# A change to a kernel

A Trainium2 kernel in raw Bass. Each change is traced through the code before it is run; then its result is given, and at the end why.

## The inputs

From the reference program:

~~~python
kernel_name = 'mk_perceiver_d2_seqx_r2_d7f2dc'
~~~

The reference program's inputs, by name, type and shape:

~~~text
x: float32 [1, 512, 512]
ctx_1024: float32 [1, 8192, 512]
mask_S2_ik0: int32 [8192]
L0_xattn_qkv_w: float32 [1536, 512]
L0_xattn_proj_w: float32 [512, 512]
L0_xattn_proj_b: float32 [512]
L0_attn_sin: float32 [2048, 32]
L0_attn_cos: float32 [2048, 32]
L0_attn_decay: float32 [16, 2, 1]
L0_attn_Wq: float32 [512, 512]
L0_attn_Wv: float32 [512, 512]
L0_attn_Wo: float32 [512, 512]
L0_attn_Wg: float32 [512, 512]
L0_attn_ln_g: float32 [512]
L0_attn_ln_b: float32 [512]
L0_ffn_w_gate: float32 [1536, 512]
L0_ffn_w_up: float32 [1536, 512]
L0_ffn_w_down: float32 [512, 1536]
L1_xattn_Wq: float32 [512, 512]
L1_xattn_Wkv: float32 [64, 512]
L1_xattn_Wc: float32 [512, 512]
L1_attn_W_in: float32 [2320, 512]
L1_attn_conv_w: float32 [1280, 4]
L1_attn_conv_b: float32 [1280]
L1_attn_dt_bias: float32 [16]
L1_attn_A_log: float32 [16]
L1_attn_D: float32 [16]
L1_attn_norm_w: float32 [1024]
L1_attn_W_out: float32 [512, 1024]
L1_ffn_w1: float32 [2048, 512]
L1_ffn_conv_w: float32 [2048, 1, 3]
L1_ffn_conv_b: float32 [2048]
L1_ffn_w2: float32 [512, 2048]
~~~

## The kernel

This version passes the check below. Parts that the changes do not touch are left out, as marked.

~~~python
from contextlib import ExitStack
import concourse.bass as bass
from concourse import mybir
F32 = mybir.dt.float32
F16 = mybir.dt.float16
BF16 = mybir.dt.bfloat16
I32 = mybir.dt.int32
U32 = mybir.dt.uint32
ALU = mybir.AluOpType
ACT = mybir.ActivationFunctionType
AX = mybir.AxisListType
RMAX = bass.bass_isa.ReduceOp.max
RADD = bass.bass_isa.ReduceOp.add
P = 128
D = 512
DT = D // P
N = 512
NT = N // P
# ... lines 19 to 24 left out
ROUND = 12582912.0
FF0 = 1536
F0T = FF0 // P
# ... lines 28 to 80 left out
def perceiver_kernel(nc, a, out, stages=6):
    ctx = ExitStack()
    with ctx:
# ... lines 84 to 87 left out
        X = sb("X", [P, NT, D], F32)
        XN = sb("XN", [P, NT, D], F32)
        XT = sb("XT", [P, DT, N], F32)
        IDENT = sb("IDENT", [P, P], F32)
# ... lines 92 to 102 left out
        EPSC = sb("EPSC", [P, 1], F32)
        STATS = sb("STATS", [P, NT, 6], F32)
        MV = sb("MV", [P, NT, 2], F32)
        STD = sb("STD", [P, NT], F32)
        RSTD = sb("RSTD", [P, NT], F32)
        COLS = sb("COLS", [P, 64], F32)
        SM = sb("SM", [P, 64], F32)
        arena = sb("arena", [P, 178 * 256], F32)
        PS = ctx.enter_context(nc.psum_tensor("PS", [P, 8, 512], F32))
        def view(at, shape, dt=F32):
# ... lines 113 to 141 left out
        x_done = sem("x_done")
        out_psum = sem("out_psum")
        ln_stats = sem("ln_stats")
        ln_var = sem("ln_var")
        ln_std = sem("ln_std")
        ln_rstd = sem("ln_rstd")
        ln_xn = sem("ln_xn")
        xt_psum = sem("xt_psum")
        xt_ready = sem("xt_ready")
        dve_order = sem("dve_order")
        settled = sem("settled")
        act_order = sem("act_order")
# ... lines 154 to 187 stand in the diff
                act.copy(XT[:, c, :], PS[:, c, :]).then_inc(xt_ready, 1)
        class Order:
            def __init__(self, eng, s):
                self.eng, self.s, self.n = eng, s, 0
            def add(self, n):
                self.n += n
# ... lines 194 to 200 left out
            def wait(self):
                self.eng.wait_ge(self.s, self.n)
# ... lines 203 to 211 left out
        RUNMAX = view(168 * K, [N])
        COLMAX = view(170 * K, [N])
        WQ = view(0, [DT, D])
        WK = view(8 * K, [DT, D])
        WQK = view(16 * K, [DT, D])
        WVT = XN
        PROJT = XT
        O = view(0, [NT, D])
        Z = view(8 * K, [DT, D])
        BIAS = view(16 * K, [D])
        s0_wqk_psum = sem("s0_wqk_psum")
        s0_wqk = sem("s0_wqk")
# ... lines 224 to 245 left out
        s0_z = sem("s0_z")
# ... lines 247 to 252 left out
        def s0_sp(sp):
# ... lines 254 to 262 left out
            sp.dma_start(WVT[:, :, :], a["wvT0"].rearrange("(t p) c -> p t c", p=P)).then_inc(w_in[0], 16)
            sp.dma_start(PROJT[:, :, :], a["projT0"].rearrange("(t p) c -> p t c", p=P)).then_inc(w_in[0], 16)
# ... lines 265 to 296 left out
        def s0_pool(pool, link):
            with pool.Fori(0, PAIRS) as i:
                for b in range(2):
# ... lines 300 to 303 left out
                    pool.tensor_scalar(CHI[:, b], CR[:, b], 1.0, 0.0, ALU.mult, ALU.add).then_inc(s0_hi, 1)
                    pool.wait_ge(s0_hi, c + 1 + AHEAD_SPLIT)
                    pool.tensor_tensor(CLO[:, b], CR[:, b], CHI[:, b], ALU.subtract).then_inc(s0_lo, 1)
# ... lines 307 to 310 left out
            with pool.Fori(0, PAIRS) as i:
                for b in range(2):
                    c = i * 2 + b
                    for j in range(CH):
                        pool.tensor_tensor(ST[:, c * CH + j, :], ST[:, c * CH + j, :], COLMAX,
                                           ALU.subtract).then_inc(s0_shift, 1)
# ... lines 317 to 320 left out
                            settle(pool)
# ... lines 322 to 328 stand in the diff
            transpose_x_act(act, 0)
# ... lines 330 to 338 left out
            with act.Fori(0, PAIRS) as i:
                for b in range(2):
                    c = i * 2 + b
                    for j in range(CH):
# ... lines 343 to 347 left out
                        settle(act)
# ... lines 349 to 359 stand in the diff
                dve.wait_ge(s0_q_hi, c + 1)
                dve.scalar_tensor_tensor(out=QLO[:, c, :], in0=PS[:, c, :], scalar=Q_SCALE, in1=QHI[:, c, :],
                                         op0=ALU.mult, op1=ALU.subtract).then_inc(s0_q_lo, 1)
# ... lines 363 to 372 left out
            with dve.Fori(0, PAIRS) as i:
                for b in range(2):
# ... lines 375 to 379 left out
                    for j in range(CH):
                        k = c * CH + j
                        dve.wait_ge(s0_c_hi, k + 1 + AHEAD_TILES)
                        dve.scalar_tensor_tensor(out=CLO[:, b, j, :], in0=CR[:, b, j, :],
                                                 scalar=MASKC[:, b, j:j + 1], in1=CHI[:, b, j, :],
                                                 op0=ALU.mult, op1=ALU.subtract).then_inc(s0_c_lo, 1)
                        dve.wait_ge(s0_p_hi, k + 1)
                        dve.wait_ge(s0_pv, k + 2)
                        dve.tensor_tensor(PLO[:, j, :], ST[:, k, :], PHI[:, j, :],
                                          ALU.subtract).then_inc(s0_p_lo, 1)
                        dve.wait_ge(s0_sum, k + 1)
                        dve.tensor_tensor(PSUMS, PSUMS, ST[:, k, :], ALU.add).then_inc(s0_sum, 1)
            dve.wait_ge(pe_marks, PE_MARK["s0_den"])
            link(dve.reciprocal(COLS[:, 0:NT], PS[:, 4, 0:NT]))
            for t in range(NT):
                dve.tensor_scalar(O[:, t, :], PS[:, t, :], COLS[:, t:t + 1], None, ALU.mult).then_inc(s0_o, 1)
            for p in range(4):
                requantise(dve, link, p)
            dve.wait_ge(bias_in, 16)
# ... lines 399 to 406 stand in the diff
                for d in range(DT):
# ... lines 408 to 414 stand in the diff
                for c in range(DT):
                    ins = pe.matmul(PS[:, e, :], WQK[:, c, e * P:(e + 1) * P], XT[:, c, :],
# ... lines 417 to 460 left out
            pe.wait_ge(w_in[0], 64)
# ... lines 462 to 476 stand in the diff
        Y = view(58 * K, [DT, N])
# ... lines 478 to 489 left out
        def s1_loads(sp):
            for n, name in enumerate(("WvT", "WqT", "WgT", "WoT")):
                sp.dma_start(RW[:, n], a[name].rearrange("(t p) c -> p t c", p=P)).then_inc(w_in[1], 16)
            for dst, name in ((LAM, "lam"), (LNG, "lng"), (LNB, "lnb")):
                sp.dma_start(dst, a[name]).then_inc(w_in[1], 16)
        def s1_pool(pool, link):
            scale_pieces(pool, 0, 10)
# ... lines 497 to 506 stand in the diff
                    act.wait_ge(raw_in[r % 2], 16 * (r // 2 + 1))
# ... lines 508 to 517 left out
            for e in range(DT):
                act.wait_ge(s1_cent, e + 1)
                act.activation(SQ[:, e, :], Y[:, e, :], ACT.Square).then_inc(s1_sq, 1)
# ... lines 521 to 527 stand in the diff
                dve.wait_ge(s1_proj, 3 * e + 1)
                dve.tensor_tensor_scan(STATE[:, e, :], LAM[:, e:e + 1].to_broadcast([P, N]), PS[:, (3 * e) % 8, :],
                                       0.0, ALU.mult, ALU.add).then_inc(s1_state, 1)
                dve.wait_ge(s1_state, e + 1)
                dve.wait_ge(s1_proj, 3 * e + 2)
                dve.tensor_tensor(Y[:, e, :], PS[:, (3 * e + 1) % 8, :], STATE[:, e, :],
# ... lines 534 to 537 left out
            for e in range(DT):
                dve.tensor_tensor(Y[:, e, :], Y[:, e, :], PS[:, 4, :], ALU.subtract).then_inc(s1_cent, 1)
            dve.wait_ge(act_marks, ACT_MARK["s1_std"])
            dve.reciprocal(RSTDB, RSTDB).then_inc(dve_marks, 1)
            dve.wait_ge(dve_marks, DVE_MARK["s1_rstd"])
            dve.wait_ge(s1_gate, DT)
            for e in range(DT):
                link(dve.scalar_tensor_tensor(out=Y[:, e, :], in0=Y[:, e, :], scalar=LNG[:, e:e + 1], in1=RSTDB,
                                              op0=ALU.mult, op1=ALU.mult))
                dve.scalar_tensor_tensor(out=Y[:, e, :], in0=Y[:, e, :], scalar=LNB[:, e:e + 1], in1=GATE[:, e, :],
                                         op0=ALU.add, op1=ALU.mult).then_inc(s1_mod, 1)
            requantise(dve, link, 9)
            dve.wait_ge(pool_marks, POOL_MARK["s1_wall"])
            link(dve.tensor_reduce(W_MEAN[:, :], COLS[:, 56:64].rearrange("p (w n) -> p w n", w=2), AX.X, ALU.add))
            link(dve.tensor_scalar(W_MEAN[:, :], W_MEAN[:, :], 1.0 / (FF1 * D), 1e-5, ALU.mult, ALU.max))
# ... lines 553 to 563 stand in the diff
                    g = 3 * e + n
# ... lines 565 to 570 stand in the diff
            pe.wait_ge(s1_y, DT)
            pe.wait_ge(s1_gate, DT)
            for e in range(DT):
                ins = pe.matmul(PS[:, 4, :], MEANW[:, :], Y[:, e, :], start=(e == 0), stop=(e == DT - 1))
# ... lines 575 to 578 left out
            ins.then_inc(pe_marks, 1)
# ... lines 580 to 586 stand in the diff
        GT = view(24 * K, [F0T, N])
        SG = view(48 * K, [F0T, N])
        PIECE = FF0
        PIECES = 3 * F0T * D // PIECE
# ... lines 591 to 594 left out
        FW = view(106 * K, [3, F0T * D])
# ... lines 596 to 598 left out
        DNW = FW[:, 2].rearrange("p (t o) -> p t o", t=F0T)
        TILE_MAG = view(105 * K, [2, F0T])
        SLICES = 3
        PER = F0T // SLICES
        AM = COLS[:, 8:13]
# ... lines 604 to 612 left out
        s2_mag = sem("s2_mag")
        s2_tmag = sem("s2_tmag")
# ... lines 615 to 632 left out
        def requantise(dve, link, p):
            if p < PIECES:
# ... lines 635 to 638 left out
                dve.reciprocal(BRC[:, p, :], BSC[:, p, :]).then_inc(s2_brc, 1)
# ... lines 640 to 653 left out
        def add_round(act, p):
            act.wait_ge(s2_scaled, p + 1)
            act.activation(FRAW[:, p % 4, :], FRAW[:, p % 4, :], ACT.Copy, bias=ROUND).then_inc(s2_rounded, 1)
        def tiles(v, k):
            return v[:, k * PER:(k + 1) * PER, :]
        def s2_pool(pool, link):
            for n in range(4):
                if n == 1:
                    scale_pieces(pool, 10, PIECES)
                pool.wait_ge(s2_mag, n + 1)
                pool.partition_all_reduce(AR[:, n:n + 1], AM[:, n:n + 1], P, RMAX).then_inc(s2_all, 1)
            pool.wait_ge(s2_scale, 4)
            for k in range(SLICES):
                link(pool.tensor_scalar(tiles(UP, k), tiles(UP, k), RC[:, 3:4], ROUND, ALU.mult, ALU.add))
                pool.tensor_scalar(tiles(UP, k), tiles(UP, k), -ROUND, SC[:, 3:4], ALU.add, ALU.mult).then_inc(s2_up_q, 1)
            pool.wait_ge(s2_mag, 5)
            pool.partition_all_reduce(AR[:, 4:5], AM[:, 4:5], P, RMAX).then_inc(s2_all, 1)
        def take_up(act, start, end):
            for g in range(start, end):
# ... lines 673 to 679 stand in the diff
                act.copy(GT[:, g, :], PS[:, g % 8, :]).then_inc(s2_gt, 1)
# ... lines 681 to 683 left out
            for k in range(SLICES):
                act.activation(tiles(GT, k), tiles(GT, k), ACT.Copy, scale=RC[:, 1:2], bias=ROUND).then_inc(s2_gt_r, 1)
            take_up(act, 0, 3)
            for k in range(SLICES):
                act.wait_ge(s2_gt_q, k + 1)
                act.activation(tiles(SG, k), tiles(GT, k), ACT.Sigmoid).then_inc(s2_sg, 1)
                take_up(act, 3 + k, 4 + k)
            for k in range(SLICES):
                act.wait_ge(s2_sg, k + 1)
                act.activation(tiles(SG, k), tiles(SG, k), ACT.Copy, scale=65536.0, bias=ROUND).then_inc(s2_sg_r, 1)
                take_up(act, 6 + k, 7 + k)
            take_up(act, 9, F0T)
            act.wait_ge(s2_scale, 3)
            for k in range(SLICES):
                act.activation(tiles(GT, k), tiles(GT, k), ACT.Copy, scale=RC[:, 2:3], bias=ROUND).then_inc(s2_p_r, 1)
            act.wait_ge(s2_scale, 5)
            for k in range(SLICES):
                act.activation(tiles(GT, k), tiles(GT, k), ACT.Copy, scale=RC[:, 4:5], bias=ROUND).then_inc(s2_h_r, 1)
        def s2_dve(dve, link):
            def scale_of(n, last=None):
                dve.wait_ge(s2_all, n + 1)
                if last is not None:
                    link(dve.tensor_scalar(AR[:, n:n + 1], AR[:, n:n + 1], SC[:, last:last + 1], None, ALU.mult))
                link(dve.tensor_scalar(SC[:, n:n + 1], AR[:, n:n + 1], 1.0 / 32767.0, 1e-12, ALU.mult, ALU.max))
                if last is None:
                    dve.reciprocal(RC[:, n:n + 1], SC[:, n:n + 1]).then_inc(s2_scale, 1)
                else:
                    link(dve.reciprocal(RC[:, n:n + 1], SC[:, n:n + 1]))
# ... lines 712 to 722 stand in the diff
                dve.tensor_scalar(XN[:, t, :], XN[:, t, :], ROUND, SC[:, 0:1], ALU.subtract, ALU.mult).then_inc(ln_xn, 1)
            def tile_magnitude(n, v, g, copied):
                dve.wait_ge(copied, g + 1)
                dve.tensor_reduce(TILE_MAG[:, n, g:g + 1], v[:, g, :], AX.X, ALU.max,
                                  apply_absolute_value=True).then_inc(s2_tmag, 1)
            for g in range(F0T):
# ... lines 729 to 735 stand in the diff
                dve.wait_ge(s2_gt_r, k + 1)
                dve.tensor_scalar(tiles(GT, k), tiles(GT, k), ROUND, SC[:, 1:2], ALU.subtract,
# ... lines 738 to 740 left out
            for k in range(SLICES):
                dve.wait_ge(s2_sg_r, k + 1)
                link(dve.tensor_scalar(tiles(SG, k), tiles(SG, k), ROUND, 65535.0, ALU.subtract, ALU.min))
                link(dve.scalar_tensor_tensor(out=tiles(GT, k), in0=tiles(SG, k), scalar=1.0 / 65536.0, in1=tiles(GT, k),
                                              op0=ALU.mult, op1=ALU.mult))
                dve.tensor_reduce(TILE_MAG[:, 0, k:k + 1], tiles(GT, k), AX.XY, ALU.max,
                                  apply_absolute_value=True).then_inc(s2_tmag, 1)
# ... lines 748 to 759 stand in the diff
                dve.wait_ge(s2_p_r, k + 1)
                dve.wait_ge(s2_up_q, k + 1)
                link(dve.scalar_tensor_tensor(out=tiles(GT, k), in0=tiles(GT, k), scalar=ROUND, in1=tiles(UP, k),
# ... lines 763 to 769 stand in the diff
                dve.wait_ge(s2_h_r, k + 1)
# ... lines 771 to 781 stand in the diff
                    at = n * F0T + g
                    if at >= 8:
                        if at - 8 < F0T:
                            pe.wait_ge(s2_gt, at - 7)
# ... lines 786 to 791 stand in the diff
            pe.wait_ge(s2_w, PIECES)
# ... lines 793 to 802 stand in the diff
        WV1 = view(96 * K, [DT, DH])
# ... lines 804 to 859 left out
        def s3_sp(sp):
# ... lines 861 to 866 left out
            sp.wait_ge(s2_up_psum, F0T)
            with sp.Fori(0, PAIRS) as i:
# ... lines 869 to 872 left out
                sp.wait_ge(x_done, NT * 3)
# ... lines 874 to 876 left out
        def s3_pool(pool, link):
# ... lines 878 to 883 left out
            pool.wait_ge(s2_up_psum, F0T)
            with pool.Fori(0, PAIRS) as i:
                for b in range(2):
# ... lines 887 to 890 left out
                    pool.tensor_scalar(CHI3[:, b], CR3[:, b], 1.0, 0.0, ALU.mult, ALU.add).then_inc(s3_hi, 1)
                    pool.wait_ge(s3_hi, c + 1 + AHEAD_SPLIT)
                    pool.tensor_tensor(CLO3[:, b], CR3[:, b], CHI3[:, b], ALU.subtract).then_inc(s3_lo, 1)
            pool.wait_ge(x_done, NT * 3)
# ... lines 895 to 900 left out
            for u in range(UNITS):
                pool.wait_ge(s3_rs, u + 1)
# ... lines 903 to 909 stand in the diff
                act.copy(QHI3[:, e, :], PS[:, 4 + e, :]).then_inc(s3_q_hi, 1)
                act.wait_ge(s3_q_lo, e + 1)
                act.activation(QS[:, e, :], PS[:, 4 + e, :], ACT.Copy, scale=float(DH) ** -0.5).then_inc(s3_qs, 1)
            for c in range(DT):
                act.wait_ge(s3_memt_psum, c + 1)
                act.copy(MEMT[:, c, :], PS[:, c, :]).then_inc(s3_memt, 1)
            def turn(u):
# ... lines 917 to 920 left out
                act.copy(PTB[:, h % 2, :, t * P:(t + 1) * P],
                         PS[:, 4 + u % 2, :].rearrange("p (m l) -> p m l", m=NT)).then_inc(s3_pt[1], 1)
            for u in range(UNITS + LAG):
                if u < UNITS:
# ... lines 925 to 927 left out
                    act.activation(PB[:, u % 6, :], PS[:, u % 4, :], ACT.Exp, bias=NMAX[:, u:u + 1],
# ... lines 929 to 931 left out
                if u >= LAG + 3 and (u - LAG - 3) % 16 == 15:
                    g = (u - LAG - 3) // 16
                    act.wait_ge(s3_pv, 4 * (g + 1))
                    act.copy(ATTT[:, g, :], PS[:, 6 + g % 2, :]).then_inc(s3_attt, 1)
# ... lines 936 to 942 stand in the diff
            with dve.Fori(0, PAIRS) as i:
# ... lines 944 to 959 left out
                dve.tensor_scalar(TMID, TMID, -1.0, ROUND, ALU.max, ALU.add).then_inc(s3_whole, 1)
                dve.wait_ge(s3_whole, i + 1)
                dve.tensor_scalar(W12B[:, i, :], TMID, ROUND, None, ALU.subtract).then_inc(s3_tern, 1)
            dve.wait_ge(pool_marks, POOL_MARK["s3_iota"])
            link(dve.tensor_copy(FROM_ENDF, FROM_END))
            link(dve.tensor_reduce(BEST, TOPV.rearrange("p c t -> p t c"), AX.X, ALU.max))
            link(dve.tensor_tensor(TOPI, FROM_ENDF, TOPI, ALU.subtract))
            link(dve.tensor_tensor(TOPV, TOPV, BEST.unsqueeze(1).to_broadcast([P, NCH, NT]), ALU.is_equal))
            link(dve.tensor_tensor(TOPI, TOPI, TOPV, ALU.mult))
            link(dve.tensor_reduce(BEST, TOPI.rearrange("p c t -> p t c"), AX.X, ALU.max))
            dve.tensor_scalar(MEMIDX, BEST, -1.0, float(M), ALU.mult, ALU.add).then_inc(dve_marks, 1)
# ... lines 971 to 980 left out
            for u in range(UNITS + LAG):
                if u < UNITS:
                    dve.wait_ge(s3_logits, u + 1)
                    dve.tensor_reduce(NMAX[:, u:u + 1], PS[:, u % 4, :], AX.X, ALU.max,
                                      negate=True).then_inc(s3_nmax, 1)
                if 1 <= u <= UNITS:
                    dve.wait_ge(s3_p, u)
                    dve.reciprocal(RS3[:, u - 1:u], RS3[:, u - 1:u]).then_inc(s3_rs, 1)
# ... lines 989 to 1002 stand in the diff
            pe.wait_ge(s3_q_lo, DT)
# ... lines 1004 to 1021 left out
            for c in range(DT):
                for t in range(NT):
                    ins = pe.transpose(PS[:, c, t * P:(t + 1) * P], MEM[:, t, c * P:(c + 1) * P], IDENT[:, :])
# ... lines 1025 to 1042 left out
            def turn(u):
# ... lines 1044 to 1046 left out
                for m in range(NT):
                    ins = pe.transpose(PS[:, 4 + u % 2, m * P:(m + 1) * P], PB[:, u % 6, m * P:(m + 1) * P],
                                       IDENT[:, :])
# ... lines 1050 to 1067 left out
            for t in range(NT):
                for c in range(DT):
# ... lines 1070 to 1075 stand in the diff
        CV = view(106 * K, [CVT, N])
        ZG = view(127 * K, [NT, SSM_I])
# ... lines 1078 to 1097 left out
        NLA = view(SMALL + 2816, [SSM_H])
# ... lines 1099 to 1129 left out
        def s4_sp(sp):
            sp.wait_ge(x_done, NT * 4)
# ... lines 1132 to 1134 left out
                sp.dma_start(dst, a[name].partition_broadcast(P)).then_inc(small_in, 16)
        def s4_pool(pool, link):
# ... lines 1137 to 1143 stand in the diff
            link(act.activation(DTE, DTE, ACT.Exp, scale=-1.0))
            act.wait_ge(small_in, 6 * 16)
            link(act.activation(ALOG, ALOG, ACT.Exp))
            act.activation(DTE, DTE, ACT.Ln, bias=1.0).then_inc(act_marks, 1)
            for g in range(CVT + 2):
                if g < CVT:
                    act.wait_ge(s4_conv_psum, g + 1)
                    act.copy(XBC[:, g, 3:], PS[:, g % 4, :]).then_inc(s4_conv_in, 1)
# ... lines 1152 to 1158 left out
            for q in range(NT):
# ... lines 1160 to 1163 left out
                for h in range(SSM_H):
                    act.wait_ge(s4_decay_psum, (SSM_H * q + h) // 4 + 1)
                    ins = act.activation(DECAY[:, h, :], PS[:, 4 + h // 4, (h % 4) * P:(h % 4 + 1) * P], ACT.Exp,
                                         bias=NLA[:, h:h + 1])
# ... lines 1168 to 1173 left out
            act.activation(RMS, MS, ACT.Sqrt, scale=1.0 / SSM_I, bias=EPSC[:, 0:1]).then_inc(act_marks, 1)
            for c in range(IT):
                act.wait_ge(s4_yt_psum, c + 1)
                if c == 0:
# ... lines 1178 to 1184 stand in the diff
                              DTB.unsqueeze(1).to_broadcast([P, NT, SSM_H]), ALU.add).then_inc(dve_marks, 1)
            dve.wait_ge(act_marks, ACT_MARK["s4_softplus"])
            link(dve.scalar_tensor_tensor(out=DTV, in0=DTV, scalar=0.0, in1=DTE, op0=ALU.max, op1=ALU.add))
# ... lines 1188 to 1190 left out
            for g in range(CVT):
                dve.wait_ge(s4_conv_in, g + 1)
                link(dve.tensor_scalar(CV[:, g, :], XBC[:, g, 0:N], CONVW[:, g, 0:1], CONVB[:, g:g + 1],
                                       ALU.mult, ALU.add))
                for k in range(1, 4):
                    ins = dve.scalar_tensor_tensor(out=CV[:, g, :], in0=XBC[:, g, k:k + N], scalar=CONVW[:, g, k:k + 1],
                                                   in1=CV[:, g, :], op0=ALU.mult, op1=ALU.add)
# ... lines 1198 to 1203 left out
            for q in range(NT):
# ... lines 1205 to 1210 left out
                dve.tensor_tensor(LA[:, 1, :], LA[:, 2, :], LA[:, 0, :], ALU.subtract).then_inc(s4_la, 1)
# ... lines 1212 to 1226 left out
                link(dve.tensor_tensor(YS[:, q, :], PS[:, 0:2, :].rearrange("p a b -> p (a b)"), YS[:, q, :], ALU.add))
                if q:
# ... lines 1229 to 1231 left out
                    link(dve.tensor_tensor(YS[:, q, :], YS[:, q, :], TMP, ALU.add))
# ... lines 1233 to 1238 left out
                dve.tensor_tensor(HS, HS, PS[:, 6:8, :].rearrange("p a b -> p (a b)"), ALU.add).then_inc(s4_hs, 1)
            dve.wait_ge(act_marks, ACT_MARK["s4_rms"])
            link(dve.reciprocal(RMS, RMS))
# ... lines 1242 to 1255 stand in the diff
            for g in range(CVT):
                if g >= 4:
                    pe.wait_ge(s4_conv_in, g - 3)
                for c in range(DT):
                    ins = pe.matmul(PS[:, g % 4, :], WIN[:, c, SSM_I + g * P:SSM_I + (g + 1) * P], XT[:, c, :],
                                    start=(c == 0), stop=(c == DT - 1))
                ins.then_inc(s4_conv_psum, 1)
            for g in range(2 * NT):
# ... lines 1264 to 1266 left out
                for c in range(DT):
                    ins = pe.matmul(PS[:, 4 + half, :], XT[:, c, t * P:(t + 1) * P],
# ... lines 1269 to 1273 left out
            for q in range(NT):
# ... lines 1275 to 1278 left out
                for c in range(IT):
                    pe.transpose(PS[:, c // 4, (c % 4) * P:(c % 4 + 1) * P], CV[:, c, cols], IDENT[:, :])
# ... lines 1281 to 1284 left out
                for g in range(4):
                    for h in range(4):
                        at = PS[:, 4 + g, h * P:(h + 1) * P]
# ... lines 1288 to 1308 left out
            for c in range(IT):
                if c >= 4:
                    pe.wait_ge(s4_yt, c - 3)
                for t in range(NT):
                    ins = pe.transpose(PS[:, c % 4, t * P:(t + 1) * P], YS[:, t, c * P:(c + 1) * P], IDENT[:, :])
                ins.then_inc(s4_yt_psum, 1)
            pe.wait_ge(s4_yt, IT)
            for t in range(NT):
                for c in range(IT):
# ... lines 1318 to 1323 stand in the diff
        HT = view(89 * K, [F1T, N + 2])
# ... lines 1325 to 1333 left out
        XCL = COLS[:, 0:4]
        XSC = COLS[:, 4:8]
# ... lines 1336 to 1344 left out
        def s5_sp(sp):
            sp.wait_ge(x_done, NT * 5)
            sp.dma_start(FCW, a["fconvw"]).then_inc(w_in[5], 16)
            sp.dma_start(FCB, a["fconvb"]).then_inc(w_in[5], 16)
        def s5_pool(pool, link):
            pool.wait_ge(x_done, NT * 5)
            pool.memset(HT[:, :, 0:1], 0.0)
            pool.memset(HT[:, :, N + 1:N + 2], 0.0).then_inc(pool_marks, 1)
# ... lines 1353 to 1359 stand in the diff
            for g in range(F1T):
                act.wait_ge(s5_conv, g + 1)
                act.activation(CO[:, g, :], CO[:, g, :], ACT.Silu).then_inc(s5_silu, 1)
                act.wait_ge(s5_silu, g + 1)
# ... lines 1364 to 1379 stand in the diff
            dve.tensor_copy(ROWSC, PS[:, 4, :]).then_inc(dve_marks, 1)
# ... lines 1381 to 1383 left out
            def magnitude(g):
                dve.wait_ge(s5_habs, g + 1)
                dve.wait_ge(s5_mag, g + 1)
                dve.tensor_tensor(AMX, HABS[:, g % 2, :], AMX, ALU.max).then_inc(s5_mag, 1)
            for g in range(F1T):
# ... lines 1389 to 1391 left out
                link(dve.tensor_scalar(CO[:, g, :], HT[:, g, 0:N], FCW[:, g, 0:1], FCB[:, g:g + 1], ALU.mult, ALU.add))
                link(dve.scalar_tensor_tensor(out=CO[:, g, :], in0=HT[:, g, 1:N + 1], scalar=FCW[:, g, 1:2],
                                              in1=CO[:, g, :], op0=ALU.mult, op1=ALU.add))
                dve.scalar_tensor_tensor(out=CO[:, g, :], in0=HT[:, g, 2:N + 2], scalar=FCW[:, g, 2:3],
                                         in1=CO[:, g, :], op0=ALU.mult, op1=ALU.add).then_inc(s5_conv, 1)
                if g:
                    magnitude(g - 1)
            magnitude(F1T - 1)
# ... lines 1400 to 1402 left out
            link(dve.reciprocal(HSC, AMB))
            link(dve.tensor_scalar(HSC, HSC, 127.0, None, ALU.mult))
            for g in range(F1T):
                link(dve.tensor_tensor(CO[:, g, :], CO[:, g, :], HSC, ALU.mult))
                dve.tensor_scalar(HQ[:, g, :], CO[:, g, :], ROUND, ROUND, ALU.add, ALU.subtract).then_inc(s5_hq, 1)
            dve.wait_ge(pe_marks, PE_MARK["s5_col_psum"])
            link(dve.tensor_scalar(OSC, PS[:, 4, 0:NT], 1.0 / 127.0, W_MEAN[:, 1:2], ALU.mult, ALU.mult))
            for t in range(NT):
                dve.wait_ge(out_psum, NT * 5 + t + 1)
# ... lines 1412 to 1430 stand in the diff
            pe.wait_ge(dve_marks, DVE_MARK["s5_amb2"])
            for t in range(NT):
# ... lines 1433 to 1435 left out
            for t in range(NT):
# ... lines 1437 to 1439 left out
                ins.then_inc(out_psum, 1)
# ... lines 1441 to 1448 left out
        def _(sp):
            sp.dma_start(X[:, :, :], a["x"].rearrange("(t p) c -> p t c", p=P)).then_inc(x_in, 16)
            for part in SP_PARTS[:stages]:
                part(sp)
            sp.wait_ge(x_done, NT * stages)
            sp.dma_start(out.rearrange("(t p) c -> p t c", p=P), X[:, :, :]).then_inc(out_done, 16)
# ... lines 1455 to 1494 left out
~~~

## The check

Each version is built for the chip and then run in the instruction-level simulator with its race detector on. The run must end, and the outputs must be finite and agree with the reference within bounds. A version can fail by a data race, a semaphore race, a deadlock, NaN or inf, wrong values, a read of memory that it has not written, or a refusal by the build. The simulator fills memory that was never written with NaN and refuses most reads of bytes that still belong to an earlier tile.

## Change 1, to the kernel above

~~~diff
--- before.py
+++ after.py
@@ -154,34 +154,30 @@
         pool_order = sem("pool_order")
         def settle(eng):
             eng.sem_inc(settled, 1)
-        def layernorm_dve(dve, stage, link, finish=True):
-            if stage:
-                dve.wait_ge(x_done, NT * stage)
-            for t in range(NT):
-                dve.bn_stats(STATS[:, t, :], X[:, t, :]).then_inc(ln_stats, 1)
-            dve.wait_ge(ln_stats, NT * (stage + 1))
-            for t in range(NT):
-                dve.bn_aggr(MV[:, t, :], STATS[:, t, :]).then_inc(ln_var, 1)
-            dve.wait_ge(ln_std, stage + 1)
-            dve.reciprocal(RSTD[:, :], STD[:, :]).then_inc(ln_rstd, 1)
-            dve.wait_ge(ln_rstd, stage + 1)
-            for t in range(NT):
-                ins = dve.tensor_scalar(XN[:, t, :], X[:, t, :], MV[:, t, 0:1], RSTD[:, t:t + 1],
-                                        ALU.subtract, ALU.mult)
-                if finish:
-                    ins.then_inc(ln_xn, 1)
-                else:
-                    ins.then_inc(dve_order, 1)
-                    link.add(1)
-        def layernorm_act(act, stage):
-            act.wait_ge(ln_var, NT * (stage + 1))
-            act.activation(STD[:, :], MV[:, :, 1], ACT.Sqrt, bias=EPSC[:, 0:1]).then_inc(ln_std, 1)
-        def transpose_x_pe(pe, stage):
-            pe.wait_ge(ln_xn, NT * (stage + 1))
+        def norm_tile(dve, stage, t):
+            n = NT * stage + t + 1
+            dve.bn_stats(STATS[:, t, :], X[:, t, :]).then_inc(ln_stats, 1)
+            dve.wait_ge(ln_stats, n)
+            dve.bn_aggr(MV[:, t, :], STATS[:, t, :]).then_inc(ln_var, 1)
+            dve.wait_ge(ln_std, n)
+            dve.reciprocal(RSTD[:, t:t + 1], STD[:, t:t + 1]).then_inc(ln_rstd, 1)
+            dve.wait_ge(ln_rstd, n)
+            return dve.tensor_scalar(XN[:, t, :], X[:, t, :], MV[:, t, 0:1], RSTD[:, t:t + 1],
+                                     ALU.subtract, ALU.mult)
+        def norm_act(act, stage):
+            for t in range(NT):
+                act.wait_ge(ln_var, NT * stage + t + 1)
+                act.activation(STD[:, t:t + 1], MV[:, t, 1:2], ACT.Sqrt, bias=EPSC[:, 0:1]).then_inc(ln_std, 1)
+        def add_tile(dve, stage, t):
+            dve.wait_ge(out_psum, NT * stage + t + 1)
+            dve.tensor_tensor(X[:, t, :], PS[:, 4 + t, :], X[:, t, :], ALU.add).then_inc(x_done, 1)
+            dve.wait_ge(x_done, NT * stage + t + 1)
+        def turn_tile(pe, stage, t):
+            pe.wait_ge(ln_xn, NT * stage + t + 1)
             for c in range(DT):
-                for t in range(NT):
-                    ins = pe.transpose(PS[:, c, t * P:(t + 1) * P], XN[:, t, c * P:(c + 1) * P], IDENT[:, :])
-                ins.then_inc(xt_psum, 1)
+                ins = pe.transpose(PS[:, c, t * P:(t + 1) * P], XN[:, t, c * P:(c + 1) * P], IDENT[:, :])
+                if t == NT - 1:
+                    ins.then_inc(xt_psum, 1)
         def transpose_x_act(act, stage):
             for c in range(DT):
                 act.wait_ge(xt_psum, DT * stage + c + 1)
@@ -322,7 +318,7 @@
                         pool.tensor_scalar(CHI[:, b, j, :], CR[:, b, j, :], MASKC[:, b, j:j + 1], 0.0,
                                            ALU.mult, ALU.add).then_inc(s0_c_hi, 1)
         def s0_act(act, link):
-            layernorm_act(act, 0)
+            norm_act(act, 0)
             for c in range(DT):
                 act.wait_ge(s0_wqk_psum, c + 1)
                 act.copy(WQK[:, c, :], PS[:, 4 + c, :]).then_inc(s0_wqk, 1)
@@ -349,11 +345,12 @@
                         act.copy(PHI[:, j, :], ST[:, k, :]).then_inc(s0_p_hi, 1)
             for c in range(DT):
                 act.wait_ge(s0_z_psum, c + 1)
-                act.copy(Z[:, c, :], PS[:, 4 + c, :]).then_inc(s0_z, 1)
+                act.copy(Z[:, c, :], PS[:, c, :]).then_inc(s0_z, 1)
                 if c:
                     add_round(act, c - 1)
         def s0_dve(dve, link):
-            layernorm_dve(dve, 0, link)
+            for t in range(NT):
+                norm_tile(dve, 0, t).then_inc(ln_xn, 1)
             dve.wait_ge(mask_in, 16)
             dve.tensor_scalar(MASK[:, :], MASKI[:, :], 0.0, None, ALU.not_equal).then_inc(dve_marks, 1)
             for c in range(DT):
@@ -399,8 +396,8 @@
             for t in range(NT):
                 link(dve.tensor_tensor(X[:, t, :], X[:, t, :], BIAS, ALU.add))
             for t in range(NT):
-                dve.wait_ge(out_psum, t + 1)
-                dve.tensor_tensor(X[:, t, :], PS[:, t, :], X[:, t, :], ALU.add).then_inc(x_done, 1)
+                add_tile(dve, 0, t)
+                norm_tile(dve, 1, t).then_inc(ln_xn, 1)
         def s0_pe(pe):
             pe.wait_ge(w_in[0], 32)
             for c in range(DT):
@@ -408,7 +405,8 @@
                     ins = pe.matmul(PS[:, 4 + c, :], WQ[:, d, c * P:(c + 1) * P], WK[:, d, :],
                                     start=(d == 0), stop=(d == DT - 1))
                 ins.then_inc(s0_wqk_psum, 1)
-            transpose_x_pe(pe, 0)
+            for t in range(NT):
+                turn_tile(pe, 0, t)
             pe.wait_ge(xt_ready, DT)
             pe.wait_ge(s0_wqk, DT)
             for e in range(DT):
@@ -462,15 +460,18 @@
             pe.wait_ge(s0_o, NT)
             for c in range(DT):
                 for t in range(NT):
-                    ins = pe.matmul(PS[:, 4 + c, :], O[:, t, c * P:(c + 1) * P], PROJT[:, t, :],
+                    ins = pe.matmul(PS[:, c, :], O[:, t, c * P:(c + 1) * P], PROJT[:, t, :],
                                     start=(t == 0), stop=(t == NT - 1))
                 ins.then_inc(s0_z_psum, 1)
             pe.wait_ge(s0_z, DT)
             for t in range(NT):
                 for c in range(DT):
-                    ins = pe.matmul(PS[:, t, :], WVT[:, c, t * P:(t + 1) * P], Z[:, c, :],
+                    ins = pe.matmul(PS[:, 4 + t, :], WVT[:, c, t * P:(t + 1) * P], Z[:, c, :],
                                     start=(c == 0), stop=(c == DT - 1))
                 ins.then_inc(out_psum, 1)
+                if t:
+                    turn_tile(pe, 1, t - 1)
+            turn_tile(pe, 1, NT - 1)
         RW = view(18 * K, [4, DT, D])
         STATE = view(50 * K, [DT, N])
         SQ = STATE
@@ -497,10 +498,10 @@
             pool.wait_ge(s1_abs, 8)
             pool.partition_all_reduce(COLS[:, 56:64], COLS[:, 48:56], P, RADD).then_inc(pool_marks, 1)
         def s1_act(act, link):
+            norm_act(act, 1)
             act.wait_ge(x_done, NT * 1)
             for r in range(2):
                 act.dma_start(WABS[:, r, :], a["w12"][r]).then_inc(raw_in[r], 16)
-            layernorm_act(act, 1)
             transpose_x_act(act, 1)
             for e in range(DT):
                 for r in (2 * e, 2 * e + 1):
@@ -521,7 +522,6 @@
             act.wait_ge(pe_marks, PE_MARK["s1_var"])
             act.activation(RSTDB, PS[:, 5, :], ACT.Sqrt, bias=EPSC[:, 0:1]).then_inc(act_marks, 1)
         def s1_dve(dve, link):
-            layernorm_dve(dve, 1, link)
             requantise(dve, link, 4)
             dve.wait_ge(w_in[1], 7 * 16)
             for e in range(DT):
@@ -553,11 +553,11 @@
             dve.reciprocal(W_RECIP[:, :].rearrange("p (w n) -> p w n", w=2),
                            W_MEAN[:, :].unsqueeze(2).to_broadcast([P, 2, 4])).then_inc(dve_marks, 1)
             for t in range(NT):
-                dve.wait_ge(out_psum, NT * 1 + t + 1)
-                dve.tensor_tensor(X[:, t, :], PS[:, t, :], X[:, t, :], ALU.add).then_inc(x_done, 1)
+                add_tile(dve, 1, t)
+                link(norm_tile(dve, 2, t))
+                dve.tensor_reduce(TILE_MAG[:, 0, t:t + 1], XN[:, t, :], AX.X, ALU.max,
+                                  apply_absolute_value=True).then_inc(s2_tmag, 1)
         def s1_pe(pe):
-            transpose_x_pe(pe, 1)
-            pe.wait_ge(xt_ready, DT * 2)
             pe.wait_ge(w_in[1], 7 * 16)
             for e in range(DT):
                 for n in range(3):
@@ -565,6 +565,8 @@
                     if g >= 8:
                         pe.wait_ge((s1_state, s1_y, s1_gate)[(g - 8) % 3], (g - 8) // 3 + 1)
                     for c in range(DT):
+                        if g == 0:
+                            pe.wait_ge(xt_ready, DT + c + 1)
                         ins = pe.matmul(PS[:, g % 8, :], RW[:, n, c, e * P:(e + 1) * P], XT[:, c, :],
                                         start=(c == 0), stop=(c == DT - 1))
                     ins.then_inc(s1_proj, 1)
@@ -580,7 +582,7 @@
             pe.wait_ge(s1_mod, DT)
             for t in range(NT):
                 for e in range(DT):
-                    ins = pe.matmul(PS[:, t, :], Y[:, e, t * P:(t + 1) * P], RW[:, 3, e, :],
+                    ins = pe.matmul(PS[:, 4 + t, :], Y[:, e, t * P:(t + 1) * P], RW[:, 3, e, :],
                                     start=(e == 0), stop=(e == DT - 1))
                 ins.then_inc(out_psum, 1)
         UP = view(0, [F0T, N])
@@ -673,7 +675,7 @@
                 act.wait_ge(s2_up_psum, g + 1)
                 act.copy(UP[:, g, :], PS[:, (F0T + g) % 8, :]).then_inc(s2_up, 1)
         def s2_act(act, link):
-            layernorm_act(act, 2)
+            norm_act(act, 2)
             transpose_x_act(act, 2)
             for g in range(F0T):
                 act.wait_ge(s2_gt_psum, g + 1)
@@ -712,11 +714,8 @@
                     dve.tensor_scalar(RC[:, n:n + 1], RC[:, n:n + 1], SC[:, last:last + 1], None,
                                       ALU.mult).then_inc(s2_scale, 1)
                 dve.wait_ge(s2_scale, n + 1)
-            def magnitude(n, v):
-                dve.tensor_reduce(AM[:, n:n + 1], v, AX.XY, ALU.max, apply_absolute_value=True).then_inc(s2_mag, 1)
-            layernorm_dve(dve, 2, link, finish=False)
-            link.wait()
-            magnitude(0, XN[:, :, :])
+            dve.wait_ge(s2_tmag, NT)
+            dve.tensor_reduce(AM[:, 0:1], TILE_MAG[:, 0, 0:NT], AX.X, ALU.max).then_inc(s2_mag, 1)
             scale_of(0)
             link(dve.tensor_scalar(XN[:, :, :], XN[:, :, :], RC[:, 0:1], ROUND, ALU.mult, ALU.add))
             for t in range(NT):
@@ -729,7 +728,7 @@
                 tile_magnitude(0, GT, g, s2_gt)
                 if g % 2 and g < 8:
                     requantise(dve, link, 10 + g // 2)
-            dve.wait_ge(s2_tmag, F0T)
+            dve.wait_ge(s2_tmag, NT + F0T)
             dve.tensor_reduce(AM[:, 1:2], TILE_MAG[:, 0, :], AX.X, ALU.max).then_inc(s2_mag, 1)
             scale_of(1)
             for k in range(SLICES):
@@ -748,12 +747,12 @@
                 if k < 2:
                     for g in range(4 + 2 * k, 6 + 2 * k):
                         tile_magnitude(1, UP, g, s2_up)
-            dve.wait_ge(s2_tmag, F0T + 8 + SLICES)
+            dve.wait_ge(s2_tmag, NT + F0T + 8 + SLICES)
             dve.tensor_reduce(AM[:, 2:3], TILE_MAG[:, 0, 0:SLICES], AX.X, ALU.max).then_inc(s2_mag, 1)
             scale_of(2)
             for g in range(8, F0T):
                 tile_magnitude(1, UP, g, s2_up)
-            dve.wait_ge(s2_tmag, 2 * F0T + SLICES)
+            dve.wait_ge(s2_tmag, NT + 2 * F0T + SLICES)
             dve.tensor_reduce(AM[:, 3:4], TILE_MAG[:, 1, :], AX.X, ALU.max).then_inc(s2_mag, 1)
             scale_of(3)
             for k in range(SLICES):
@@ -763,7 +762,7 @@
                                               op0=ALU.subtract, op1=ALU.mult))
                 dve.tensor_reduce(TILE_MAG[:, 1, k:k + 1], tiles(GT, k), AX.XY, ALU.max,
                                   apply_absolute_value=True).then_inc(s2_tmag, 1)
-            dve.wait_ge(s2_tmag, 2 * F0T + 2 * SLICES)
+            dve.wait_ge(s2_tmag, NT + 2 * F0T + 2 * SLICES)
             dve.tensor_reduce(AM[:, 4:5], TILE_MAG[:, 1, 0:SLICES], AX.X, ALU.max).then_inc(s2_mag, 1)
             scale_of(4, last=2)
             for k in range(SLICES):
@@ -771,11 +770,11 @@
                 dve.tensor_scalar(tiles(GT, k), tiles(GT, k), ROUND, SC[:, 4:5], ALU.subtract,
                                   ALU.mult).then_inc(s2_hid, 1)
             for t in range(NT):
-                dve.wait_ge(out_psum, NT * 2 + t + 1)
-                dve.tensor_tensor(X[:, t, :], PS[:, t, :], X[:, t, :], ALU.add).then_inc(x_done, 1)
+                add_tile(dve, 2, t)
+                norm_tile(dve, 3, t).then_inc(ln_xn, 1)
         def s2_pe(pe):
-            transpose_x_pe(pe, 2)
-            pe.wait_ge(xt_ready, DT * 3)
+            for t in range(NT):
+                turn_tile(pe, 2, t)
             for n, (w, psum) in enumerate(((GTW, s2_gt_psum), (UPW, s2_up_psum))):
                 pe.wait_ge(s2_w, 4 * n + 4)
                 for g in range(F0T):
@@ -786,6 +785,8 @@
                         else:
                             pe.wait_ge(s2_up, at - 7 - F0T)
                     for c in range(DT):
+                        if at == 0:
+                            pe.wait_ge(xt_ready, DT * 2 + c + 1)
                         ins = pe.matmul(PS[:, at % 8, :], w[:, c, g * P:(g + 1) * P], XT[:, c, :],
                                         start=(c == 0), stop=(c == DT - 1))
                     ins.then_inc(psum, 1)
@@ -793,10 +794,12 @@
             for g in range(F0T):
                 pe.wait_ge(s2_hid, g // PER + 1)
                 for t in range(NT):
-                    ins = pe.matmul(PS[:, t, :], GT[:, g, t * P:(t + 1) * P], DNW[:, g, :],
+                    ins = pe.matmul(PS[:, 4 + t, :], GT[:, g, t * P:(t + 1) * P], DNW[:, g, :],
                                     start=(g == 0), stop=(g == F0T - 1))
                     if g == F0T - 1:
                         ins.then_inc(out_psum, 1)
+            for t in range(NT):
+                turn_tile(pe, 3, t)
         W12B = view(53 * K, [8, 2048], BF16)
         WQ1 = view(86 * K, [DT, D])
         WK1 = view(94 * K, [DT, P])
@@ -903,7 +906,7 @@
                 pool.tensor_scalar(PB[:, u % 6, :], PB[:, u % 6, :], RS3[:, u:u + 1], 1.0,
                                    ALU.mult, ALU.mult).then_inc(s3_pn, 1)
         def s3_act(act, link):
-            layernorm_act(act, 3)
+            norm_act(act, 3)
             transpose_x_act(act, 3)
             for e in range(DT):
                 act.wait_ge(s3_q_psum, e + 1)
@@ -936,7 +939,6 @@
             act.wait_ge(s3_pv, ATT_H)
             act.copy(ATTT[:, DT - 1, :], PS[:, 6 + (DT - 1) % 2, :]).then_inc(s3_attt, 1)
         def s3_dve(dve, link):
-            layernorm_dve(dve, 3, link)
             for e in range(DT):
                 dve.wait_ge(s3_q_hi, e + 1)
                 dve.tensor_tensor(QLO3[:, e, :], PS[:, 4 + e, :], QHI3[:, e, :], ALU.subtract).then_inc(s3_q_lo, 1)
@@ -989,14 +991,14 @@
                 if u >= LAG and (u - LAG) % 2 == 0:
                     turn(u - LAG)
             for t in range(NT):
-                dve.wait_ge(out_psum, NT * 3 + t + 1)
-                dve.tensor_tensor(X[:, t, :], PS[:, 4 + t, :], X[:, t, :], ALU.add).then_inc(x_done, 1)
+                add_tile(dve, 3, t)
+                norm_tile(dve, 4, t).then_inc(ln_xn, 1)
         def s3_pe(pe):
-            transpose_x_pe(pe, 3)
-            pe.wait_ge(xt_ready, DT * 4)
             pe.wait_ge(w_in[3], 64)
             for e in range(DT):
                 for c in range(DT):
+                    if e == 0:
+                        pe.wait_ge(xt_ready, DT * 3 + c + 1)
                     ins = pe.matmul(PS[:, 4 + e, :], WQ1[:, c, e * P:(e + 1) * P], XT[:, c, :],
                                     start=(c == 0), stop=(c == DT - 1))
                 ins.then_inc(s3_q_psum, 1)
@@ -1070,6 +1072,9 @@
                     ins = pe.matmul(PS[:, 4 + t, :], ATTT[:, c, t * P:(t + 1) * P], WC1[:, c, :],
                                     start=(c == 0), stop=(c == DT - 1))
                 ins.then_inc(out_psum, 1)
+                if t:
+                    turn_tile(pe, 4, t - 1)
+            turn_tile(pe, 4, NT - 1)
         WIN = view(0, [DT, PROJ])
         WOUT = view(37 * K, [IT, D])
         XBC = view(85 * K, [CVT, N + 3])
@@ -1137,7 +1142,7 @@
             pool.wait_ge(x_done, NT * 4)
             pool.memset(XBC[:, :, 0:3], 0.0).then_inc(pool_marks, 1)
         def s4_act(act, link):
-            layernorm_act(act, 4)
+            norm_act(act, 4)
             transpose_x_act(act, 4)
             act.wait_ge(dve_marks, DVE_MARK["s4_dtb"])
             link(act.activation(DTE, DTV, ACT.Abs))
@@ -1178,7 +1183,6 @@
                     act.wait_ge(small_in, 6 * 16)
                 act.activation(YT[:, c, :], PS[:, c % 4, :], ACT.Copy, scale=NORMW[:, c:c + 1]).then_inc(s4_yt, 1)
         def s4_dve(dve, link):
-            layernorm_dve(dve, 4, link)
             dve.wait_ge(small_in, 6 * 16)
             dve.wait_ge(pe_marks, PE_MARK["s4_dt_psum"])
             dve.tensor_tensor(DTV, PS[:, 6, 0:NT * SSM_H].rearrange("p (t h) -> p t h", t=NT),
@@ -1242,14 +1246,14 @@
             for q in range(NT):
                 dve.tensor_scalar(YS[:, q, :], YS[:, q, :], RMS[:, q:q + 1], None, ALU.mult).then_inc(s4_yn, 1)
             for t in range(NT):
-                dve.wait_ge(out_psum, NT * 4 + t + 1)
-                dve.tensor_tensor(X[:, t, :], PS[:, 4 + t, :], X[:, t, :], ALU.add).then_inc(x_done, 1)
+                add_tile(dve, 4, t)
+                quantise_row_tile(dve, link, t)
         def s4_pe(pe):
-            transpose_x_pe(pe, 4)
-            pe.wait_ge(xt_ready, DT * 5)
             pe.wait_ge(w_in[4], 2 * 16)
             for t in range(NT):
                 for c in range(DT):
+                    if t == 0:
+                        pe.wait_ge(xt_ready, DT * 4 + c + 1)
                     ins = pe.matmul(PS[:, 6, t * SSM_H:(t + 1) * SSM_H], XT[:, c, t * P:(t + 1) * P],
                                     WIN[:, c, PROJ - SSM_H:PROJ], start=(c == 0), stop=(c == DT - 1))
             ins.then_inc(pe_marks, 1)
@@ -1318,6 +1322,9 @@
                     ins = pe.matmul(PS[:, 4 + t, :], YT[:, c, t * P:(t + 1) * P], WOUT[:, c, :],
                                     start=(c == 0), stop=(c == IT - 1))
                 ins.then_inc(out_psum, 1)
+                if t:
+                    turn_tile(pe, 5, t - 1)
+            turn_tile(pe, 5, NT - 1)
         W1B = view(53 * K, [DT, FF1], BF16)
         W2B = view(69 * K, [F1T, D], BF16)
         XQT = view(85 * K, [DT, N], BF16)
@@ -1353,7 +1360,7 @@
             pool.wait_ge(s5_mag, F1T + 1)
             pool.partition_all_reduce(AMB, AMX, P, RMAX).then_inc(pool_marks, 1)
         def s5_act(act, link):
-            layernorm_act(act, 5)
+            norm_act(act, 5)
             for c in range(DT):
                 act.wait_ge(xt_psum, DT * 5 + c + 1)
                 act.copy(XQT[:, c, :], PS[:, c, :]).then_inc(xt_ready, 1)
@@ -1364,16 +1371,15 @@
                 if g >= 2:
                     act.wait_ge(s5_mag, g)
                 act.activation(HABS[:, g % 2, :], CO[:, g, :], ACT.Abs).then_inc(s5_habs, 1)
+        def quantise_row_tile(dve, link, t):
+            link(norm_tile(dve, 5, t))
+            link(dve.tensor_reduce(XCL[:, t:t + 1], XN[:, t, :], AX.X, ALU.max, apply_absolute_value=True))
+            link(dve.tensor_scalar(XCL[:, t:t + 1], XCL[:, t:t + 1], 1e-5, None, ALU.max))
+            link(dve.reciprocal(XSC[:, t:t + 1], XCL[:, t:t + 1]))
+            link(dve.tensor_scalar(XSC[:, t:t + 1], XSC[:, t:t + 1], 127.0, None, ALU.mult))
+            link(dve.tensor_scalar(XN[:, t, :], XN[:, t, :], XSC[:, t:t + 1], ROUND, ALU.mult, ALU.add))
+            dve.tensor_scalar(XN[:, t, :], XN[:, t, :], ROUND, None, ALU.subtract).then_inc(ln_xn, 1)
         def s5_dve(dve, link):
-            layernorm_dve(dve, 5, link, finish=False)
-            link.wait()
-            link(dve.tensor_reduce(XCL, XN[:, :, :], AX.X, ALU.max, apply_absolute_value=True))
-            link(dve.tensor_scalar(XCL, XCL, 1e-5, None, ALU.max))
-            link(dve.reciprocal(XSC, XCL))
-            link(dve.tensor_scalar(XSC, XSC, 127.0, None, ALU.mult))
-            for t in range(NT):
-                link(dve.tensor_scalar(XN[:, t, :], XN[:, t, :], XSC[:, t:t + 1], ROUND, ALU.mult, ALU.add))
-                dve.tensor_scalar(XN[:, t, :], XN[:, t, :], ROUND, None, ALU.subtract).then_inc(ln_xn, 1)
             dve.tensor_scalar(XINV, XCL, 1.0 / 127.0, W_MEAN[:, 0:1], ALU.mult, ALU.mult).then_inc(dve_marks, 1)
             dve.wait_ge(w_in[5], 32)
             dve.wait_ge(pe_marks, PE_MARK["s5_row_psum"])
@@ -1412,19 +1418,19 @@
                 dve.scalar_tensor_tensor(out=X[:, t, :], in0=PS[:, t, :], scalar=OSC[:, t:t + 1], in1=X[:, t, :],
                                          op0=ALU.mult, op1=ALU.add).then_inc(x_done, 1)
         def s5_pe(pe):
-            transpose_x_pe(pe, 5)
             pe.wait_ge(dve_marks, DVE_MARK["s5_xinv"])
             for t in range(NT):
                 ins = pe.matmul(PS[:, 4, t * P:(t + 1) * P], XINV[:, t:t + 1].to_broadcast([P, P]), IDENT[:, :],
                                 start=True, stop=True)
             ins.then_inc(pe_marks, 1)
-            pe.wait_ge(xt_ready, DT * 6)
             pe.wait_ge(s3_tern, 8)
             pe.wait_ge(dve_marks, DVE_MARK["s5_row"])
             for g in range(F1T):
                 if g >= 8:
                     pe.wait_ge(s5_h, g - 7)
                 for c in range(DT):
+                    if g == 0:
+                        pe.wait_ge(xt_ready, DT * 5 + c + 1)
                     ins = pe.matmul(PS[:, g % 8, :], W1B[:, c, g * P:(g + 1) * P], XQT[:, c, :],
                                     start=(c == 0), stop=(c == DT - 1))
                 ins.then_inc(s5_h_psum, 1)
~~~

### Trace

1. Hunks in the diff's order.
- Helpers: `layernorm_dve`, `layernorm_act` and `transpose_x_pe` go. `norm_tile`, `norm_act`, `add_tile` and `turn_tile` come. They touch STATS, MV, STD, RSTD, XN, X, PS banks 0-3 (transposes), banks 4-7 (adds), and `ln_*`, `xt_psum`, `x_done`, `out_psum`.
- s0: Z goes to banks 0-3, the output to banks 4-7. DVE norms tile t for stage 1 right after adding tile t. PE turns tile t-1 after output tile t.
- s1: `norm_act` moves before the `x_done` wait; the leading norm and transpose go; `xt_ready` is waited per c at g == 0. The output moves to banks 4-7, with norm 2 and a reduce into TILE_MAG[:, 0, t].
- s2: the stage 2 magnitude comes from TILE_MAG[:, 0, 0:NT]; `s2_tmag` constants grow by NT; PE turns for stages 2 and 3; output banks 4-7.
- s3, s4: norm and turn for the next stage at the tail; per-c `xt_ready` waits.
- s5: `quantise_row_tile` runs from the s4 tail; the stage head loses the norm.

2. Counts of the norm semaphores. `ln_stats`, `ln_var`, `ln_std`, `ln_rstd` each rise by one per tile, and `n = NT * stage + t + 1`: stage 0 waits 1, 2, 3, 4; stage 1 waits 5..8; stage 5 ends at 24. `norm_act` waits `ln_var` with the same formula and increments `ln_std` once per tile. Does ACT ever wait for DVE while DVE waits for ACT? For stage 1 tile 0, DVE needs ACT to have left s0_act, whose last work is copying Z. PE produces Z before any output tile, so ACT reaches `norm_act(act, 1)`. That pairing is live.

3. `ln_xn` and `xt_psum`. Stage 0 adds 4 to `ln_xn` and stage 1 another 4. `turn_tile(pe, 1, 0)` waits 5, `turn_tile(pe, 1, 3)` waits 8. Only t == 3 increments `xt_psum`, once per c, giving 4 per stage, which matches ACT's `DT * stage + c + 1`. Stage 2 takes its `ln_xn` increments from the requantised XN in s2_dve, one per tile, so waits 9..12 match.

4. PSUM in the s0 tail. Z now writes banks 0-3, formerly the PV sums that DVE reads into O; `pe.wait_ge(s0_o, NT)` stands before. Bank 4, columns 0:NT, held the denominators; the reciprocal precedes O, so output bank 4 is free by then. Transposes to banks 0-3 follow `pe.wait_ge(s0_z, DT)`, after ACT has copied Z. The banks are clean here.

5. SBUF in the s0 tail: who still reads XN when DVE writes it? The kernel has `WVT = XN`, loaded by `sp.dma_start(WVT[:, :, :], a["wvT0"]...)`. The output matmul reads `WVT[:, c, t * P:(t + 1) * P]` for all c in 0..3. As XN, that is XN[:, c, 128t:128t+128] in every one of the four row blocks.
- PE, t = 0: reads columns 0:128 of blocks 0-3, then `out_psum` becomes 1.
- DVE: `add_tile(dve, 0, 0)` waits `out_psum` >= 1, and `norm_tile(dve, 1, 0)` writes XN[:, 0, :], all 512 columns.
- PE, t = 1, with no wait before it (the turn comes after it under `if t:`): reads WVT[:, 0, 128:256], inside the bytes DVE writes.

The DVE write waits on `out_psum` >= 1, `x_done`, `ln_stats`, `ln_std` and `ln_rstd`. None depends on PE's t = 1 matmuls, and those matmuls wait on nothing from DVE. The read and the write are unordered. Before the change DVE touched XN only in s1_dve, after `out_psum` had reached NT in the add loop, so all WVT reads were done.

6. The next trips. After t = 1 PE enters `turn_tile(pe, 1, 0)` and waits `ln_xn` >= 5, so DVE's whole write of XN[:, 0, :] is complete. PE then runs t = 2, c = 0, reading WVT[:, 0, 256:384], which now holds normalised X instead of wvT0. The product is wrong on every schedule. For t = 3, block 1 has also been replaced, because `turn_tile(pe, 1, 1)` waits 6. Meanwhile norm tile 1 writes XN[:, 1, :] against t = 2, c = 1 reading WVT[:, 1, 256:384], again unordered. Could a left-out line rename WVT? The assignment `WVT = XN` and the load are printed, and no hunk moves them.

7. XT aliasing. `PROJT = XT` is read only by the Z matmuls, which precede `s0_z`. ACT writes XT for stage 1 after `xt_psum` >= 5, later than that. The alias causes no clash.

8. s1 tail. Outputs go to banks 4-7 after `pe.wait_ge(s1_mod, DT)`. Bank 4 (mean) was read by the `s1_cent` subtractions and bank 5 by ACT's Sqrt; both precede `s1_mod` through RSTDB. XN is written for stage 2 after `out_psum` >= 5, and PE's stage 1 turns are earlier in its order. TILE_MAG at 105K is now written in stage 1; s1's views in lines 478 to 489 are left out, so that overlap is undecided.

9. `s2_tmag`: 4 from s1, then 12 GT tiles for 16, matching `NT + F0T`. Next come 8 UP tiles and 3 slices for 27, then the last 4 UP for 31, then 3 for 34; all agree. GT tile 0 overwrites TILE_MAG[:, 0, 0] only after `scale_of(0)` waited `s2_all`, which follows the reduce that read it.

10. s2 to s5 tails. Stage 2's output banks 4-7 are filled after `s2_hid`, which follows the UP copies. Stage 3's turns go to banks 0-3 after the attention work. s4's `quantise_row_tile` is bound before the parts run, since they are called later. XCL lies in COLS[:, 0:4]; the s0 reciprocals there are long dead. XINV reads XCL after each write was linked. Each `xt_ready` wait, such as `DT * 5 + c + 1`, is the old total split per c.

11. Weighing. The defect lies in the s0 tail: DVE's `norm_tile(dve, 1, 0)` writes XN[:, 0, :] while PE's t = 1 matmuls still read the same bytes as WVT with nothing ordering them. With the race detector on, this unordered pair comes first. The wrong values of t = 2 and t = 3 are certain too, but show only in the final comparison. The forecast is a data race, with wrong values as the runner-up should the detector miss it.

Verdict before the run: it fails with a data race (chance of passing: 3 in 100).

### Result

The version failed with a data race.

~~~text
RaceCondition: Single-core race (core 0)
WRITE(XN) without proper synchronization with prior op READ(XN) which is PE instruction #1617, but this WRITE is only synchronized with PE instructions through #1616.
Prior Instruction I-4123 :  PE Matmult out=[dt.float32@PS_set+2560:[[4096, 128], [1, 512]]] in=[dt.float32@arena_set+2048:[[45568, 128], [1, 512]], dt.float32@XN_set+128:[[2048, 128], [1, 128]]] start_tensor_calc=True stop_tensor_calc=False tile_size=(128, 128) tile_position=(0, 0) 
Current Instruction I-2156 : DVE TensorScalarPtr wait:S[ln_rstd]>=5 out=[dt.float32@XN_set:[[2048, 128], [1, 512]]] in=[dt.float32@X_set:[[2048, 128], [1, 512]], dt.float32@MV_set:[[8, 128], [1, 1]], dt.float32@RSTD_set:[[4, 128], [1, 1]]] op0=AluOpType.subtract reverse0=False op1=AluOpType.mult reverse1=False apply_transpose=False is_tensor_scalar_addr=False is_scalar_tensor_tensor=False is_tensor_tensor_scan=False negate_second_output=False  update:S[ln_xn]++1
~~~

## Trying a fix

Steps 5 and 6 found this fault: instruction I-2156 is `norm_tile(dve, 1, 0)`, and I-4123 is PE's t = 1, c = 0 read of `WVT`, one instruction past the synchronised #1616. The norm writes must follow `out_psum` >= 4, and PE's turns must leave the output loop with them.

~~~diff
--- before.py
+++ after.py
@@ -398,4 +398,5 @@
             for t in range(NT):
                 add_tile(dve, 0, t)
+            for t in range(NT):
                 norm_tile(dve, 1, t).then_inc(ln_xn, 1)
         def s0_pe(pe):
@@ -470,7 +471,6 @@
                                     start=(c == 0), stop=(c == DT - 1))
                 ins.then_inc(out_psum, 1)
-                if t:
-                    turn_tile(pe, 1, t - 1)
-            turn_tile(pe, 1, NT - 1)
+            for t in range(NT):
+                turn_tile(pe, 1, t)
         RW = view(18 * K, [4, DT, D])
         STATE = view(50 * K, [DT, N])
~~~

The last `add_tile(dve, 0, 3)` waits `out_psum` >= 4, so every `WVT` read ends before the first write of `XN`. PE no longer waits `ln_xn` >= 5 inside the output loop, which would otherwise deadlock against that wait. All counts stay as they were. The remaining risk is a second fault hidden behind the first: `TILE_MAG` written in stage 1, or an alias of `XN` in the left-out views. A pass is likelier. Chance of passing: 80 in 100.

The patched version passed the check.

The run confirms the new order for the race and the counts; the patched version was not run on a chip. The patch cures the fault but gives up the stage 1 norms and turns between output tiles. Moving `WVT` off XN, to bytes that nothing else uses meanwhile, would also do, so "must follow `out_psum` >= 4" holds only under that alias. "The first write of `XN`" is the first stage 1 write: stage 0's norm wrote it earlier.

## Why change 1 failed

A semaphore count for output tile t covers PE's reads up to that tile only. Under `WVT = XN` each later tile still reads all four row blocks, so no row block is free before tile 3 has read it. Before the change the stage 1 norm stood in s1_dve, behind adds that had waited for all four `out_psum` increments; the TensorE page of the Trainium skill says that matmuls complete in program order.

A chip would be harmed: `turn_tile(pe, 1, 0)` waits for `ln_xn` 5, so tiles 2 and 3 always read an overwritten row block (not run).

The trace in hindsight. The forecast was right, and step 5 decided it. Step 6 rightly showed certain damage in tiles 2 and 3; no run compared those values.

Step 2 is false in "whose last work is copying Z": after the copy for c = 3, s0_act still runs `add_round(act, c - 1)`, that is piece 2, with its wait on `s2_scaled`. The patched version keeps that order and its run ended, so this wait blocked nothing there. Step 5 is loose in "Before the change DVE touched XN only in s1_dve": DVE wrote XN in s0_dve too, for the stage 0 norm. What holds is that its stage 1 write of XN stood in s1_dve.

Step 10's "Stage 3's turns" fits only the turns in stage 3's tail, which are `turn_tile(pe, 4, ...)`; `turn_tile(pe, 3, t)` stands in the s2 tail, before the attention work.

Step 8 left the TILE_MAG overlap open because the s1 views are left out. The patched version keeps the stage 1 writes of TILE_MAG and passed, so the check found no harm in them. The semaphore totals 16, 27, 31 and 34 recount correctly.

To carry over. When a write is moved up between the tiles of a loop on another engine, check every alias of the buffer it writes: a semaphore count for tile t does not cover the reads that later tiles still make of the bytes written.
